# A change to a kernel

A Trainium2 kernel in raw Bass. Each change is traced through the code before it is run; then its result is given, and at the end why.

## The inputs

From the reference program:

~~~python
kernel_name = 'mk_perceiver_d2_seqx_r4_be68a6'
~~~

The reference program's inputs, by name, type and shape:

~~~text
x: float32 [16, 64, 256]
ctx_1024: float32 [16, 1601, 256]
mask_BxS2_bf0: bool [16, 1601]
L0_xattn_Wq: float32 [256, 256]
L0_xattn_bq: float32 [256]
L0_xattn_Wk: float32 [256, 256]
L0_xattn_bk: float32 [256]
L0_xattn_Wv: float32 [256, 256]
L0_xattn_bv: float32 [256]
L0_xattn_Wo: float32 [256, 256]
L0_xattn_bo: float32 [256]
L0_xattn_rel_k: float32 [5, 16]
L0_xattn_rel_v: float32 [5, 16]
L0_attn_W_q: float32 [256, 256]
L0_attn_W_dkv: float32 [256, 64]
L0_attn_W_uk: float32 [64, 256]
L0_attn_W_uv: float32 [64, 256]
L0_attn_W_o: float32 [256, 256]
L0_attn_ln_gamma: float32 [64]
L0_attn_ln_beta: float32 [64]
L0_ffn_router_w: float32 [8, 256]
L0_ffn_router_b: float32 [8]
L0_ffn_w_up: float32 [8, 512, 256]
L0_ffn_w_down: float32 [8, 256, 512]
L0_ffn_shared_w_up: float32 [1, 512, 256]
L0_ffn_shared_w_down: float32 [1, 256, 512]
L1_xattn_Wq: float32 [256, 256]
L1_xattn_bq: float32 [256]
L1_xattn_Wkv: float32 [256, 512]
L1_xattn_bkv: float32 [512]
L1_xattn_Wout: float32 [256, 256]
L1_xattn_bout: float32 [256]
L1_attn_norm_in_w: float32 [256]
L1_attn_conv_w: float32 [256, 1, 4]
L1_attn_conv_b: float32 [256]
L1_attn_q_w: float32 [256, 1024]
L1_attn_k_w: float32 [256, 1024]
L1_attn_v_w: float32 [256, 1024]
L1_attn_out_w: float32 [1024, 256]
L1_attn_alpha_w: float32 [256, 1024]
L1_attn_alpha_b: float32 [1024]
L1_attn_beta_w: float32 [256, 16]
L1_attn_beta_b: float32 [16]
L1_attn_head_norm_w: float32 [16, 64]
L1_attn_u1_w: float32 [256, 64]
L1_attn_u1_b: float32 [64]
L1_attn_u2_w: float32 [64, 256]
L1_attn_u2_b: float32 [256]
L1_attn_ff_norm_w: float32 [256]
L1_attn_ff_w1: float32 [256, 1024]
L1_attn_ff_w3: float32 [256, 1024]
L1_attn_ff_w2: float32 [1024, 256]
L1_ffn_w_gate: float32 [704, 256]
L1_ffn_w_up: float32 [704, 256]
L1_ffn_w_down: float32 [256, 704]
~~~

## The kernel

This version passes the check below. Parts that the changes do not touch are left out, as marked.

~~~python
import numpy as np
import concourse.bass as bass
from concourse import mybir
from contextlib import ExitStack
F32 = mybir.dt.float32
BF16 = mybir.dt.bfloat16
U8 = mybir.dt.uint8
ALU = mybir.AluOpType
ACT = mybir.ActivationFunctionType
AXX = mybir.AxisListType.X
B, S, D = 16, 64, 256
S2 = 1601
H, HD = 16, 16
NT = B * S // 128
KC = D // 128
NCH = -(-S2 // 128)
CHK = [min(128, S2 - 128 * c) for c in range(NCH)]
NKB = -(-S2 // 512)
KBS = [(S2 + n) // NKB for n in range(NKB)][::-1]
KB0 = [sum(KBS[:n]) for n in range(NKB)]
RT = 4
RR = 128 // RT
HPT = RR // HD
NPR = 8 // RT
NEG = -1.0e30
E_MOE, F_MOE = 9, 512
RD = 4
class Bank:
# ... lines 29 to 31 left out
    def use(self, bank):
        self.local[bank] += 1
        return bank, self.local[bank]
    def value(self, bank, local):
        return self.base[bank] + self.stride[bank] * self.step + local
def loop(nc, eng, count):
    return nc.Fori(0, count, engines=bass.OrderedEngineSet([eng.engine]), hint_back_edge=True)
class Persistent:
    def __init__(self, nc, ctx, c):
        def sb(name, shape, dt=F32):
            return ctx.enter_context(nc.sbuf_tensor(name, shape, dt))
# ... lines 43 to 51 left out
        self.PS = ctx.enter_context(nc.psum_tensor("banks", [128, 8, 512], F32))
# ... lines 53 to 103 left out
def cross_attention(nc, g, n, ctx_t, w, rel=None, mask=None):
    tag = f"x{n}_"
    with nc.cleanup_on_exit(), ExitStack() as ctx:
        def sb(name, shape, dt=F32):
            return ctx.enter_context(nc.sbuf_tensor(tag + name, shape, dt))
        def sem(name):
            return nc.alloc_semaphore(tag + name)
# ... lines 111 to 122 left out
        qT = sb("qT", [128, 2, B * S])
# ... lines 124 to 128 left out
        V = sb("V", [128, 2, H, 32])
        PT = sb("PT", [128, 3, H * S])
        ones = sb("ones", [128, 128], BF16)
        mx = sb("mx", [128, H // 2, NKB])
        nm = sb("nm", [128, RT, RR])
        nmb = sb("nmb", [128, NPR, 128], BF16)
# ... lines 135 to 156 stand in the diff
            mT8 = sb("mT8", [128, B * NCH], U8)
            kbias = sb("kbias", [128, B, NCH])
            kbs = sb("kbs", [128, 2, NCH])
            mrow8 = sb("mrow8", [128, B * S2], U8)
            mb = sb("mb", [128, S2], BF16)
            mfirst = sb("mfirst", [128, 1])
        w_in, ctx_in = sem("w_in"), [[sem(f"ctx_in{p}{k}") for k in range(NKB)] for p in range(2)]
        set_v, set_p, zero_p = sem("set_v"), sem("set_p"), sem("zero_p")
# ... lines 165 to 171 stand in the diff
        dve_passed, pool_passed = sem("dve_passed"), sem("pool_passed")
        tab_done, kbs_done, e_done, rv_done = sem("tab_done"), sem("kbs_done"), sem("e_done"), sem("rv_done")
        ot_out, on_done = sem("ot_out"), sem("on_done")
        bvx_done, bias_full, bias_out = sem("bvx_done"), sem("bias_full"), sem("bias_out")
        PJ, SC, OT = [g.P[0], g.P[5], g.P[6]], g.P[1:1 + RT], g.P[7]
        WS = H * S // RT
        UN = 4 * NKB
        NSET = 4 if rel else 1
        class Schedule:
            def __init__(self, bank, ahead, attend, tail):
                self.D = bank.use(0) if rel and ahead else None
                self.K = [[bank.use(1 + gg) for gg in (0, 1)] for _ in range(NKB)] if ahead else None
                self.NM = bank.use(0) if attend else None
                self.V = [bank.use(0) for _ in range(NCH)] if attend else None
                self.DEN, self.WO = (bank.use(1), bank.use(2)) if tail else (None, None)
# ... lines 187 to 213 left out
        C_DEN, U_DEN = 2, 2
        C_WO, U_WO = 5, 6
        def later(b, k=1):
            return not (isinstance(b, int) and b < k)
        def rows(r):
            return slice(RR * r, RR * r + RR)
        block = ctx.enter_context(nc.Block())
        @block.sync
        def _(sp):
            loads = [(wq[:, :, :, :], w["wq"]), (wk[:, :, :, :], w["wk"]), (wv[:, :, :], w["wv"]),
                     (wo[:, :, :], w["wo"]), (bq[:, :], w["bq"]), (bk[:, :], w["bk"]), (bv[:, :], w["bv"]),
# ... lines 225 to 231 stand in the diff
            if rel:
                loads += [(hmask[:, :], g.c["hmask8"])]
            assert len(loads) == NLOAD, len(loads)
            for dst, src in loads:
                sp.dma_start(dst, src).then_inc(w_in, 16)
# ... lines 237 to 240 left out
            with sp.Fori(0, B // 2 - 1) as i:
                for p in (0, 1):
                    for k in range(NKB):
                        sp.wait_ge(s_full, (2 * i + p) * NCH + -(-(KB0[k] + KBS[k]) // 128))
                        sp.dma_start(cT[:, p, :, KB0[k]:KB0[k] + KBS[k]],
                                     ctx_t[bass.ds(2 * i + p + 2, 1), :, :, KB0[k]:KB0[k] + KBS[k]]
                                     .rearrange("a p c n -> p (a c) n")).then_inc(ctx_in[p][k], 16)
        @block.gpsimd
        def _(pool):
            pool.memset(V[:, :, :, :], 0.0).then_inc(zero_p, 1)
            pool.memset(ones[:, :], 1.0).then_inc(set_p, 1)
            pool.wait_ge(zero_p, 1)
            pool.memset(V[:, :, :, 16:17], 1.0).then_inc(set_p, 1)
            def body(bank, plan, i, p, flags):
# ... lines 255 to 273 stand in the diff
                            pool.wait_ge(free[pb], bank.value(pb, use))
                        pool.sem_inc(pool_passed, 1)
                        pool.tensor_copy(kbf[:, :, KB0[k]:KB0[k] + KBS[k]], kT[:, 1 - p, :, KB0[k]:KB0[k] + KBS[k]])\
                            .then_inc(kbf_done, 1)
                if attend and rel:
                    pool.wait_ge(exp_done, NCH * b + 1)
                    if later(b):
                        pool.wait_ge(rv_done, b)
                    for j in range(RD):
                        pool.tensor_tensor(
                            Ej[:, j, :].rearrange("p (h q) -> p h q", h=H),
                            PT[:, 2, :].rearrange("p (h q) -> p h q", h=H),
# ... lines 286 to 291 stand in the diff
            ln_scalar(act, g, n)
            act.wait_ge(w_in, 16 * NLOAD)
            for u in range(4):
                t, gg = divmod(u, 2)
                act.wait_ge(q_full, u + 1)
                act.activation(qT[:, gg, 512 * t:512 * t + 512], g.P[u][:, :], ACT.Identity,
                               bias=bq[:, gg:gg + 1]).then_inc(q_out, 1)
            def body(bank, plan, i, p, flags):
                ahead, attend, tail = flags
                b = 2 * i + p
                if ahead:
                    if later(b):
                        act.wait_ge(s_full, NCH * b)
                        act.wait_ge(kbf_done, NKB * b)
                    for k in range(NKB):
                        for gg in range(2):
                            pb, use = plan.K[k][gg]
                            act.wait_ge(full[pb], bank.value(pb, use))
                            act.activation(kT[:, 1 - p, gg, KB0[k]:KB0[k] + KBS[k]], PJ[pb][:, 0:KBS[k]],
                                           ACT.Identity, bias=bk[:, gg:gg + 1]).then_inc(free[pb], 1)
                    if mask:
                        if attend:
                            act.wait_ge(max_read, UN * (b + 1))
                        act.activation(mb[:, None, :], mrow8[:, None, bass.ds(S2 * (b + 1), S2)], ACT.Copy, scale=mfirst[:, :])\
                           .then_inc(mb_done, 1)
                if attend:
                    if mask:
                        act.wait_ge(kbs_done, b + 1)
                    for c in range(NCH):
                        slot = 2 if c == 0 else c % 2
                        if c == 0:
                            if later(b):
                                act.wait_ge(av_done, NCH * b)
                                if rel:
                                    act.wait_ge(e_done, RD * b)
# ... lines 327 to 329 left out
                        bias = kbs[0:CHK[c], p, c:c + 1] if mask else 0.0
                        act.activation(PT[0:CHK[c], slot, :].rearrange("p (r x) -> p r x", r=RT),
                                       g.PS[0:CHK[c], 1:1 + RT, 0:WS], ACT.Exp,
                                       scale=HD ** -0.5, bias=bias).then_inc(exp_done, 1)
                    if rel:
# ... lines 335 to 337 left out
                    if later(b):
# ... lines 339 to 343 left out
        def _(dve):
            ln_vector(dve, g, n)
            dve.wait_ge(w_in, 16 * NLOAD)
            dve.memset(nm[:, :, :], 0.0).then_inc(set_v, 1)
            if rel:
# ... lines 349 to 351 left out
            if rel:
                dve.tensor_copy(rmaskb[:, :, :], rmask[:, :, :]).then_inc(set_v, 1)
                dve.tensor_tensor(rdk[:, :], relk[:, 0:RD], relk[:, RD:RD + 1].to_broadcast([128, RD]), ALU.subtract)\
                   .then_inc(tab_done, 1)
                dve.tensor_tensor(rdv[:, :, :], relv[:, 0:RD, :], relv[:, RD:RD + 1, :].to_broadcast([128, RD, 32]),
                                  ALU.subtract).then_inc(set_v, 1)
                dve.wait_ge(tab_done, 1)
                dve.tensor_tensor(Rd[:, :, :], rdk[:, :, None].to_broadcast([128, RD, 8]),
                                  hmask[:, None, :].to_broadcast([128, RD, 8]), ALU.mult).then_inc(set_v, 1)
# ... lines 361 to 365 left out
            dve.wait_ge(q_out, 4)
            def body(bank, plan, i, p, flags):
                ahead, attend, tail = flags
                b = 2 * i + p
                if ahead:
                    if later(b):
                        dve.wait_ge(s_full, NCH * b)
                    if mask:
                        if later(b):
                            dve.wait_ge(exp_done, NCH * b)
                        dve.sem_inc(dve_passed, 1)
                        dve.tensor_copy(kbs[:, 1 - p:2 - p, :], kbias[:, bass.ds(b + 1, 1), :]).then_inc(kbs_done, 1)
# ... lines 378 to 389 stand in the diff
                    dve.tensor_copy(qbf[:, :, :, :], qbd[:, 1 - p, :, :, :]).then_inc(qbf_done, 1)
                    if rel:
                        pb, use = plan.D
# ... lines 393 to 400 stand in the diff
                    dve.reciprocal(rec[:, :], PJ[pb][:, 0:4 * S]).then_inc(free[pb], 1)
                    dve.wait_ge(free[pb], bank.value(pb, use))
                    dve.tensor_tensor(oN[:, :, :], oT[:, :, :], rec[:, :].rearrange("p (j q) -> p j q", j=4), ALU.mult)\
                       .then_inc(on_done, 1)
                def add_output():
                    pb, use = plan.WO
                    dve.wait_ge(full[pb], bank.value(pb, use))
                    if not later(b, 2):
                        dve.wait_ge(bias_out, 2)
                    tile = i if p else i - 1
                    x = g.X[64 * (1 - p):64 * (1 - p) + 64, bass.ds(tile, 1), :]
                    dve.tensor_tensor(x, x, PJ[pb][64 * (1 - p):64 * (1 - p) + 64, None, 0:D], ALU.add)\
                       .then_inc(free[pb], 1)
                def maximum(u):
                    kb, k = divmod(u, 4)
                    dve.wait_ge(max_full, UN * (b + 1) + u + 1)
                    dve.reduce_max(mx[:, H0[k]:H0[k] + 3:2, kb], g.PS[:, 5:7, 0:KBS[kb]], AXX).then_inc(max_read, 1)
                if attend:
                    pb, use = plan.NM
                    dve.wait_ge(full[pb], bank.value(pb, use))
                    dve.tensor_tensor(nmb[:, :, :], PJ[pb][:, None, 0:128].to_broadcast([128, NPR, 128]),
                                      pmask[:, :, None].to_broadcast([128, NPR, 128]), ALU.mult).then_inc(free[pb], 1)
                for c in range(NCH) if attend else ():
                    pb, use = plan.V[c]
                    dve.wait_ge(full[pb], bank.value(pb, use))
                    if later(b) or c >= 2:
                        dve.wait_ge(av_done, NCH * b + (c - 1 if c >= 2 else 0))
                    dve.tensor_copy(V[0:CHK[c], c % 2, :, 0:HD],
                                    PJ[pb][0:CHK[c], 0:D].rearrange("p (h d) -> p h d", h=H)).then_inc(free[pb], 1)
# ... lines 430 to 437 left out
                if ahead:
                    for u in range(UN) if not attend else ():
                        maximum(u)
                    dve.wait_ge(max_read, UN * (b + 2))
                    if attend:
                        pb, use = plan.NM
                        dve.wait_ge(full[pb], bank.value(pb, use))
                    dve.tensor_reduce(nm[:, :, 0:NPR], mx[:, :, :].rearrange("p (r j) k -> p r j k", r=RT), AXX, ALU.max,
                                      negate=True).then_inc(nm_done, 1)
                    if not attend:
# ... lines 448 to 453 left out
                if tail and not attend:
# ... lines 455 to 458 left out
        def _(pe):
            ln_tensor(pe, g, n)
            pe.wait_ge(w_in, 16 * NLOAD)
            xnt_ready(pe, g, n)
            for u in range(4):
                t, gg = divmod(u, 2)
                for c in range(KC):
                    last = pe.matmul(g.P[u][:, :], wq[:, c, gg, :], g.XNT[:, c, 512 * t:512 * t + 512],
                                     start=c == 0, stop=c == KC - 1)
                last.then_inc(q_full, 1)
            pe.wait_ge(bvx_done, 2 if rel else 1)
# ... lines 470 to 474 left out
            pe.wait_ge(q_out, 4)
            def body(bank, plan, i, p, flags):
                ahead, attend, tail = flags
                b = 2 * i + p
                def take(where):
                    pb, use = where
                    if not (isinstance(bank.value(pb, use), int) and bank.value(pb, use) <= 1):
                        pe.wait_ge(free[pb], bank.value(pb, use) - 1)
# ... lines 483 to 486 left out
                def maximum(u):
                    kb, k = divmod(u, 4)
                    keys = slice(KB0[kb], KB0[kb] + KBS[kb])
                    if u == 0:
                        pe.wait_ge(qbf_done, b + 2)
                        if rel:
                            pe.wait_ge(dxb_done, 2 * (b + 2))
                        if mask:
                            pe.wait_ge(mb_done, b + 2)
                        for pb, use in plan.K[NKB - 1]:
                            pe.wait_ge(free[pb], bank.value(pb, use))
                    if k == 0:
                        pe.wait_ge(kbf_done, NKB * (b + 1) + kb + 1)
                    if tail and u in (U_DEN, U_WO):
                        pb, use = plan.DEN if u == U_DEN else plan.WO
                        pe.wait_ge(free[pb], bank.value(pb, use))
                    if u:
                        pe.wait_ge(max_read, UN * (b + 1) + u)
                    more = rel and kb == 0
                    for x in (0, 1) if mask else ():
                        r = (H0[k] + 2 * x) // 2
                        pe.matmul(g.P[5 + x][:, 0:KBS[kb]], ones[rows(r), :], mb[rows(r), keys], start=True, stop=False,
                                  skip_group_check=True)
                    for x in (0, 1):
                        r, gg = divmod(H0[k] + 2 * x, 2)
                        last = pe.matmul(g.P[5 + x][:, 0:KBS[kb]], qbf[rows(r), gg, :, :].rearrange("p i q -> p (i q)"),
                                         kbf[rows(r), gg, keys], start=not mask, stop=not more, skip_group_check=True)
                    for jj in (0, 1) if more else ():
                        for x in (0, 1):
                            hp = H0[k] + 2 * x
                            last = pe.matmul(g.P[5 + x][:, 0:128], Dxb[:, jj, 128 * hp:128 * hp + 128], rmaskb[:, jj, :],
                                             start=False, stop=jj == 1, skip_group_check=True)
                    last.then_inc(max_full, 1)
                def denominators():
                    pb = take(plan.DEN)
                    if ahead:
                        pe.wait_ge(max_read, UN * (b + 1) + U_DEN)
                    pe.wait_ge(ot_out, b)
                    pe.matmul(PJ[pb][:, 0:4 * S], selden[:, :], oT[:, :, :].rearrange("p j q -> p (j q)"),
                              start=True, stop=True).then_inc(full[pb], 1)
                def output():
                    pb = take(plan.WO)
                    if ahead:
                        pe.wait_ge(max_read, UN * (b + 1) + U_WO)
                    pe.wait_ge(on_done, b)
                    for j in range(4):
                        last = pe.matmul(PJ[pb][64 * (1 - p):64 * (1 - p) + 64, 0:D], oN[:, j, :], wo[:, j, :],
                                         start=j == 0, stop=j == 3)
                    last.then_inc(full[pb], 1)
                def attend_values(c):
                    pe.wait_ge(exp_done, NCH * b + c + 1)
                    pb, use = plan.V[c]
                    pe.wait_ge(free[pb], bank.value(pb, use))
                    if c == 0 and later(b):
# ... lines 541 to 544 left out
                    for h in range(H):
                        r = 32 * (h % 4)
                        last = pe.matmul(OT[r:r + 32, S * (h // 4):S * (h // 4) + S], V[0:CHK[c], c % 2, h, :],
                                         PT[0:CHK[c], slot, S * h:S * h + S], start=c == 0 and h < 4,
                                         stop=c == NCH - 1 and not rel, skip_group_check=True)
                    last.then_inc(av_done, 1)
                def scores(c):
                    if c or later(b):
                        pe.wait_ge(exp_done, NCH * b + c)
                    more = rel and c == 0
                    for r in range(RT):
                        pe.matmul(SC[r][0:CHK[c], 0:WS], ones[rows(r), 0:CHK[c]],
                                  nmb[rows(r), :, :].rearrange("p j q -> p (j q)"), start=True, stop=False, skip_group_check=True)
                    for gg in (0, 1):
                        for r in range(RT):
                            last = pe.matmul(SC[r][0:CHK[c], HPT * S * gg:HPT * S * gg + HPT * S],
# ... lines 561 to 580 stand in the diff
                    for k in range(NKB):
                        context_in(k, 1)
                        for gg in range(2):
                            pb = take(plan.K[k][gg])
                            for c in range(KC):
                                last = pe.matmul(PJ[pb][:, 0:KBS[k]], wk[:, c, gg, :],
# ... lines 587 to 589 left out
                if attend:
                    pe.wait_ge(nm_done, b + 1)
                    pb = take(plan.NM)
                    for r in range(RT):
                        last = pe.matmul(PJ[pb][rows(r), 0:128], nm[:, r, :], g.ident[:, :], start=True, stop=True)
                    last.then_inc(full[pb], 1)
                    for c in range(NCH):
                        pb = take(plan.V[c])
                        for cc in range(KC):
                            last = pe.matmul(PJ[pb][0:CHK[c], 0:D], cT[:, p, cc, 128 * c:128 * c + CHK[c]],
                                             wv[:, cc, :], start=cc == 0, stop=cc == KC - 1)
                        last.then_inc(full[pb], 1)
                        if ahead and c in EARLY:
                            maximum(EARLY[c])
                        if c == 0:
# ... lines 605 to 611 stand in the diff
                        if ahead and c in LATE:
                            maximum(LATE[c])
                        if tail and c == C_DEN:
                            denominators()
                        if tail and c == C_WO:
                            output()
                    attend_values(NCH - 1)
                    if rel:
                        pe.wait_ge(e_done, RD * (b + 1))
                        for j in range(RD):
                            for r in range(4):
                                ej = Ej[:, j, :].rearrange("p (k r q) -> p r k q", r=4, q=S)[:, r]
                                last = pe.matmul(OT[32 * r:32 * r + 32, 0:4 * S], rdv[:, j, :], ej,
                                                 start=False, stop=j == RD - 1, skip_group_check=True)
                        last.then_inc(rv_done, 1)
                for u in range(UN) if ahead and not attend else ():
                    maximum(u)
                if tail and not attend:
# ... lines 630 to 634 left out
def latent_attention(nc, g, n, w):
    tag = f"l{n}_"
    with nc.cleanup_on_exit(), ExitStack() as ctx:
        def sb(name, shape, dt=F32):
            return ctx.enter_context(nc.sbuf_tensor(tag + name, shape, dt))
        def sem(name):
            return nc.alloc_semaphore(tag + name)
# ... lines 642 to 653 left out
        qT, kT = sb("qT", [128, KC, B * S]), sb("kT", [128, KC, B * S])
# ... lines 655 to 660 left out
        V = sb("V", [128, 2, 8, 32])
# ... lines 662 to 666 left out
        p_full, q_out, lat_out = sem("p_full"), sem("q_out"), sem("lat_out")
# ... lines 668 to 672 left out
        qbd_done, v_done = sem("qbd_done"), sem("v_done")
# ... lines 674 to 698 left out
        def later(b, k=1):
            return not (isinstance(b, int) and b < k)
        block = ctx.enter_context(nc.Block())
        @block.sync
        def _(sp):
            for dst, src in ((wq[:, :, :], w["W_q"]), (wd[:, :, :], w["W_dkv"]), (wuk[:, :], w["W_uk"]),
# ... lines 705 to 707 left out
                sp.dma_start(dst, src).then_inc(w_in, 16)
        @block.gpsimd
        def _(pool):
            pool.wait_ge(w_in, 16 * NL)
            pool.wait_ge(q_out, NT)
# ... lines 713 to 715 left out
            def body(i, p, ahead, attend):
                b = 2 * i + p
                if ahead:
                    if later(b):
                        pool.wait_ge(s_full, b)
                    pool.tensor_tensor(
                        qbd[:, 1 - p, :, :].rearrange("p c (h q) -> p c h q", h=8),
                        qT[:, :, None, bass.ds(S * (b + 1), S)].to_broadcast([128, KC, 8, S]),
                        hmask[:, None, :, None].to_broadcast([128, KC, 8, S]), ALU.mult).then_inc(qbd_done, 1)
                    if later(b):
                        pool.wait_ge(av_full, b)
                    pool.tensor_tensor(V[:, 1 - p, :, :].rearrange("p n (o d) -> p n o d", o=2),
                                       vn[:, bass.ds(b + 1, 1), :].rearrange("p a (n o d) -> p (a n) o d", o=2, d=HD),
# ... lines 729 to 731 left out
        def _(act):
            ln_scalar(act, g, n)
            act.wait_ge(w_in, 16 * NL)
            for t in range(NT):
                act.wait_ge(p_full, t + 1)
                act.activation(qn[:, t, :], g.P[t][:, 0:D], ACT.Copy).then_inc(q_out, 1)
# ... lines 738 to 746 left out
            for k in range(8):
                act.wait_ge(t_full, k + 1)
                dst = qT if k < 4 else kT
                act.activation(dst[:, :, 256 * (k % 4):256 * (k % 4) + 256],
                               g.P[k][:, :].rearrange("p (c n) -> p c n", c=KC), ACT.Copy).then_inc(t_out, 1)
            def body(i, p, ahead, attend):
                b = 2 * i + p
                if attend:
                    act.wait_ge(tr_full, b + 1)
                    if later(b):
# ... lines 757 to 762 left out
                if attend:
                    act.wait_ge(av_full, b + 1)
                    if later(b):
# ... lines 766 to 770 left out
        def _(dve):
            ln_vector(dve, g, n)
            for t in range(NT):
                dve.wait_ge(q_out, t + 1)
# ... lines 775 to 799 left out
            def body(i, p, ahead, attend):
                b = 2 * i + p
                if ahead:
# ... lines 803 to 809 left out
                    dve.reduce_max(m[:, :], x, AXX).then_inc(step, 1)
# ... lines 811 to 813 left out
                    dve.reduce_sum(den[:, :], x, AXX).then_inc(step, 1)
# ... lines 815 to 824 left out
        def _(pe):
# ... lines 826 to 836 left out
            pe.wait_ge(q_out, NT)
# ... lines 838 to 870 left out
            def body(i, p, ahead, attend):
                b = 2 * i + p
                if ahead:
                    pe.wait_ge(qbd_done, b + 2)
# ... lines 875 to 902 left out
NR = 8
FC = F_MOE // 128
def moe(nc, g, n, w):
    tag = f"e{n}_"
    with nc.cleanup_on_exit(), ExitStack() as ctx:
        def sb(name, shape, dt=F32):
            return ctx.enter_context(nc.sbuf_tensor(tag + name, shape, dt))
        def sem(name):
            return nc.alloc_semaphore(tag + name)
# ... lines 912 to 932 left out
        def _(sp):
            for dst, src in ((wr[:, :, :], w["wr"]), (br[:, :], w["br"]), (tri[:, :, :], g.c["tri"])):
                sp.dma_start(dst, src).then_inc(w_in, 16)
            def load(q, e):
                sp.dma_start(wu[:, q, :, :], w["up"][bass.ds(e, 1)].rearrange("a p c n -> p (a c) n")).then_inc(wu_in[q], 16)
                sp.dma_start(wd[:, q, :, :], w["down"][bass.ds(e, 1)].rearrange("a p c n -> p (a c) n")).then_inc(wd_in[q], 16)
# ... lines 939 to 961 left out
        def _(dve):
# ... lines 963 to 968 left out
            dve.reduce_max(m[:, :], pr[:, :, :], AXX).then_inc(acc, 1)
# ... lines 970 to 1062 left out
    link(dve.tensor_reduce(am, src, AXX, ALU.max, apply_absolute_value=True))
# ... lines 1064 to 1080 left out
def fp4_mlp(nc, g, n, w):
    tag = f"f{n}_"
    with nc.cleanup_on_exit(), ExitStack() as ctx:
        def sb(name, shape, dt=F32):
            return ctx.enter_context(nc.sbuf_tensor(tag + name, shape, dt))
        def sem(name):
            return nc.alloc_semaphore(tag + name)
# ... lines 1088 to 1116 left out
        def later(t, k=1):
            return not (isinstance(t, int) and t < k)
# ... lines 1119 to 1168 left out
        def _(dve):
# ... lines 1170 to 1180 left out
            def body(t, ahead):
# ... lines 1182 to 1195 left out
                quantize(dve, step, base + 2, (signs, PIECES + 2 + 2 * t + (1 if ahead else 0)),
                         blocks(h[:, :]), blocks(hq[:, 0:I4]), buf,
                         (lambda: dve.wait_ge(th_full, 2 * t)) if later(t) else None)
# ... lines 1199 to 1269 left out
        self.sem, self.names, self.at = sem, list(names), 0
# ... lines 1271 to 1274 left out
        self.at = (self.at + 1) % len(self.names)
        ins.then_inc(self.sem, 1)
def delta_rule(nc, g, n, w):
    tag = f"d{n}_"
    with nc.cleanup_on_exit(), ExitStack() as ctx:
        def sb(name, shape, dt=F32):
            return ctx.enter_context(nc.sbuf_tensor(tag + name, shape, dt))
        def sem(name):
            return nc.alloc_semaphore(tag + name)
# ... lines 1284 to 1290 left out
        idq = sb("idq", [128, S])
# ... lines 1292 to 1297 left out
        at = sb("at", [128, 2, HP, S])
# ... lines 1299 to 1303 left out
        X, XT = XX[:, 0], XX[:, 1]
# ... lines 1305 to 1308 left out
        V = sb("V", [128, 2, HP, DK])
# ... lines 1310 to 1332 left out
        PE = Steps(sem("pe_steps"), ["qT", "kT", "kbT"] + [f"D{f}" for f in F] + [f"M0{f}" for f in F]
# ... lines 1334 to 1339 left out
        AC = Steps(sem("act_steps"), ["qT", "kbT"]
# ... lines 1341 to 1362 left out
        def _(sp):
# ... lines 1364 to 1370 left out
            for dst, src in loads:
                sp.dma_start(dst, src).then_inc(w_in, 16)
# ... lines 1373 to 1375 left out
        def _(pool):
# ... lines 1377 to 1380 left out
            def tile(t, first):
# ... lines 1382 to 1384 left out
                for l in range(LV - 1):
                    m = 1 << l
                    nb = S // (2 * m)
                    for f in F:
                        pool.wait_ge(DV.sem, DV.reached(f"T{l + 1}", t))
# ... lines 1390 to 1490 left out
        def _(dve):
# ... lines 1492 to 1510 left out
            dve.tensor_copy(idqb[:, :], idq[:, :]).then_inc(setup, 1)
# ... lines 1512 to 1621 left out
        def _(pe):
# ... lines 1623 to 1695 left out
            def levels(t, first):
                def after(steps, name):
                    pe.wait_ge(steps.sem, steps.reached(name, t))
                    pe.sem_inc(pe_passed, 1)
# ... lines 1700 to 1730 left out
                for l in range(LV):
                    for f in F:
# ... lines 1733 to 1742 left out
                        PE.mark(heads(g.P[2 + f], lambda r, hp: C[l][r, f, hp, :],
                                      lambda r, hp: idq[r, :] if l == 0 else Y[r, f, hp, :] if l == 1 else X[r, f, hp, :],
                                      start=False, stop=True, skip_group_check=True), f"Y{l}{f}")
# ... lines 1746 to 1789 left out
def gated_mlp(nc, g, n, w):
    tag = f"g{n}_"
    with nc.cleanup_on_exit(), ExitStack() as ctx:
        def sb(name, shape, dt=F32):
            return ctx.enter_context(nc.sbuf_tensor(tag + name, shape, dt))
        def sem(name):
            return nc.alloc_semaphore(tag + name)
# ... lines 1797 to 1809 left out
        def _(sp):
            for dst, src in ((w1[:, :, :], w["w1"]), (w3[:, :, :], w["w3"]), (w2[:, :, :], w["w2"]), (fw[:, :], w["fw"])):
                sp.dma_start(dst, src).then_inc(w_in, 16)
# ... lines 1813 to 1854 left out
        def _(pe):
# ... lines 1856 to 1864 left out
            for th in (0, 1):
                for fc in range(FFC):
                    k = FFC * th + fc
                    for bank, wt, full in ((k % 2, w1, h1_full), (2 + k % 2, w3, h3_full)):
                        if k >= 2:
                            pe.wait_ge(h_out, k - 1)
                        for c in range(KC):
                            last = pe.matmul(g.P[bank], wt[:, c, 128 * fc:128 * fc + 128], g.XNT[:, c, 512 * th:512 * th + 512],
# ... lines 1873 to 1882 left out
def _chunked(w):
    k, m = w.shape
    return np.ascontiguousarray(w.reshape(k // 128, 128, m).transpose(1, 0, 2))
def _tiled(w):
    w = w.reshape(w.shape[:-1] + (RT, 2, HPT, HD))
    return np.ascontiguousarray(np.moveaxis(w, -3, -4).reshape(w.shape[:-4] + (2, 128)))
def _spread(w):
    out = np.zeros((4, 32, 4) + w.shape[1:], w.dtype)
    out[:, 0:HD] = np.moveaxis(w.reshape((4, 4, HD) + w.shape[1:]), 0, 2)
    return out.reshape((128, 4) + w.shape[1:])
def _attention_weights(wq, bq, wk, bk, wv, bv, wo, bo):
    return {
        "wq": _tiled(_chunked(wq)), "wk": _tiled(_chunked(wk)), "wv": _chunked(wv), "wo": _spread(wo),
        "bq": np.ascontiguousarray(_tiled(bq).T), "bk": np.ascontiguousarray(_tiled(bk).T),
        "bv": _spread(bv), "bo": np.tile(bo[None], (128, 1)),
    }
def _constants():
    p = np.arange(128)
    rel = np.clip(p[:, None] - np.arange(S)[None], -2, 2) + 2
# ... lines 1902 to 1907 stand in the diff
        sibling[:, lv] = (p[:, None] % S) >> lv == (i[None] >> lv) - 1
# ... lines 1909 to 1915 stand in the diff
        "causal": np.where(np.arange(S)[None] <= p[:, None] % S, 0.0, NEG),
        "tri": np.tile(np.tril(np.ones((NR, NR)), -1)[None], (128, 1, 1)),
        "eps6": np.full((128, 1), 1e-6), "bones": (p[:, None] // 64 == p[None] // 64) / 64.0,
        "bdm": p[:, None] // 64 == np.arange(2)[None], "dm": idq,
        "cm": -sibling, "cos": np.cos(angles), "sin": np.sin(angles),
    }
    c = {k: np.ascontiguousarray(v).astype(np.float32) for k, v in c.items()}
    return c | {"pm": sibling.astype(bool)}
def _arrays(i):
# ... lines 1925 to 1933 left out
    a["rel_k"] = np.tile(rk.T, (128 // HD, 1))
    relv = np.zeros((128, RD + 1, 32), rv.dtype)
    relv[:, :, 0:HD] = rv[None]
    a["rel_v"] = relv
    v4 = np.zeros((4, 32, 1), rv.dtype)
    v4[:, 0:HD, 0] = rv[None, RD]
# ... lines 1940 to 1945 left out
    a["la_gamma"], a["la_beta"] = (np.tile(i["L0_attn_ln_" + k][None], (128, 1)) for k in ("gamma", "beta"))
    up = np.concatenate([i["L0_ffn_w_up"], i["L0_ffn_shared_w_up"]])
    down = np.concatenate([i["L0_ffn_w_down"], i["L0_ffn_shared_w_down"]])
    a["mo_up"] = up.transpose(0, 2, 1).reshape(E_MOE, KC, 128, F_MOE).transpose(0, 2, 1, 3)
    a["mo_down"] = down.transpose(0, 2, 1).reshape(E_MOE, FC, 128, D).transpose(0, 2, 1, 3)
    a["mo_wr"] = _chunked(i["L0_ffn_router_w"].T)
    a["mo_br"] = np.tile(i["L0_ffn_router_b"][None], (128, 1))
    p5 = {k[8:]: v for k, v in i.items() if k.startswith("L1_attn_")}
    def columns(v):
        return np.moveaxis(v.reshape((KC, 128) + v.shape[1:]), 0, 1)
    a["db_qk"] = np.stack([_chunked(p5["q_w"]), _chunked(p5["k_w"])], 2)
# ... lines 1957 to 1960 left out
    a["db_u2b"], a["db_bb"] = np.tile(p5["u2_b"][None], (128, 1)), np.tile(p5["beta_b"][None], (128, 1))
    a["db_nw"], a["db_cb"], a["db_fw"] = columns(p5["norm_in_w"]), columns(p5["conv_b"]), columns(p5["ff_norm_w"])
    a["db_cw"] = columns(p5["conv_w"][:, 0])
    a["db_ab"], a["db_hnw"] = p5["alpha_b"].reshape(HP, 128).T, p5["head_norm_w"].reshape(HP, 128).T
    gu = np.zeros((2, IC * 128, D), i["L1_ffn_w_gate"].dtype)
    gu[0, :I4], gu[1, :I4] = i["L1_ffn_w_gate"], i["L1_ffn_w_up"]
    a["fp_gu"] = gu.reshape(2 * IC, 128, D).transpose(1, 0, 2)
    a["fp_down"] = np.pad(i["L1_ffn_w_down"], ((0, 0), (0, IP - I4))).reshape(KC, 128, IP).transpose(1, 0, 2)
    m = i["mask_BxS2_bf0"]
    mt = np.zeros((B, NCH * 128), bool)
# ... lines 1971 to 1975 left out
    return {k: np.ascontiguousarray(v) for k, v in a.items()}
def build_program(nc, i, out):
    def group(prefix):
        return {k[len(prefix):]: v for k, v in i.items() if k.startswith(prefix)}
    with ExitStack() as ctx:
        g = Persistent(nc, ctx, group("c_"))
        load_x(nc, g, i["x"])
        cross_attention(nc, g, 0, i["ctx"], group("xa0_"), rel={"k": i["rel_k"], "v": i["rel_v"], "v4": i["rel_v4"]})
        latent_attention(nc, g, 1, group("la_"))
        moe(nc, g, 2, group("mo_"))
        cross_attention(nc, g, 3, i["ctx"], group("xa1_"), mask={"T": i["mask_T"], "row": i["mask_row"]})
# ... lines 1987 to 1990 left out
def kernel(**inputs):
    import concourse.bacc as bacc
    from concourse.bass_utils import run_bass_kernel_spmd
    arrays = _arrays({k: np.asarray(v) for k, v in inputs.items()})
# ... lines 1995 to 1999 left out
    y = np.asarray(r.results[0]["out"])
    return y.transpose(1, 0, 2).reshape(B, S, D)
~~~

## The check

Each version is built for the chip and then run in the instruction-level simulator with its race detector on. The run must end, and the outputs must be finite and agree with the reference within bounds. A version can fail by a data race, a semaphore race, a deadlock, NaN or inf, wrong values, a read of memory that it has not written, or a refusal by the build. The simulator fills memory that was never written with NaN and refuses most reads of bytes that still belong to an earlier tile. The race detector takes semaphore waits and drains, with what follows from them, as order. Queue order serves between TensorE's matmuls and transposes, except in the row-tile case below; on another engine it does not order a compute instruction's write after an earlier compute instruction's read, whatever the distance. It also counts as data races, when nothing orders them, two engines on one PSUM bank and 32-partition quadrant, reads included; two matmuls from different row tiles of one tiling mode into one bank and quadrant; and two Pool instructions in which different Q7 cores both read or both write the same 16 partitions, the cores being counted from each operand's start partition. A wait on an engine's compute instruction covers its earlier compute instructions. Most reads of SBUF or PSUM bytes last written under another tensor's name are refused, padding included.

## Change 1, to the kernel above

~~~diff
--- before.py
+++ after.py
@@ -135,22 +135,25 @@
         oT = sb("oT", [128, 4, S])
         rec = sb("rec", [128, 4 * S])
         oN = sb("oN", [128, 4, S])
-        NLOAD = 18 if rel else 14
+        NLOAD = 20 if rel else 14
         if rel:
             hmask = sb("hmask", [128, 8])
             relk = sb("relk", [128, RD + 1])
             rdk = sb("rdk", [128, RD])
             Rd = sb("Rd", [128, RD, 8])
-            qs = sb("qs", [128, 2, S])
+            qs = sb("qs", [128, 2, 2, 128])
             relv = sb("relv", [128, RD + 1, 32])
             rdv = sb("rdv", [128, RD, 32])
             rv4 = sb("rv4", [128, 1])
             rmask = sb("rmask", [128, 2, 128])
             rmaskb = sb("rmaskb", [128, 2, 128], BF16)
             kmask = sb("kmask", [128, RD, S])
-            idq = sb("idq", [128, S])
+            idq = sb("idq", [128, 2, S])
+            idq8 = sb("idq8", [128, 8])
+            selj = sb("selj", [128, RD])
+            Dj = sb("Dj", [128, 2, H, RD])
             Ds = sb("Ds", [128, 2, H])
-            Dx = sb("Dx", [128, 2, 2, H * S])
+            Dx = sb("Dx", [128, 2, 2, H * 8])
             Dxb = sb("Dxb", [128, 2, H * S], BF16)
             Ej = sb("Ej", [128, RD, H * S])
         if mask:
@@ -165,7 +168,7 @@
         full = [sem("proj_full"), sem("pair_full0"), sem("pair_full1")]
         free = [sem("proj_free"), sem("pair_free0"), sem("pair_free1")]
         q_full, q_out = sem("q_full"), sem("q_out")
-        qs_done, qbd_done, qbf_done = sem("qs_done"), sem("qbd_done"), sem("qbf_done")
+        qs_done, ds_done, qbd_done, qbf_done = sem("qs_done"), sem("ds_done"), sem("qbd_done"), sem("qbf_done")
         dx_done, dxb_done, kbf_done = sem("dx_done"), sem("dxb_done"), sem("kbf_done")
         max_full, max_read, nm_done, mb_done = sem("max_full"), sem("max_read"), sem("nm_done"), sem("mb_done")
         s_full, exp_done, av_done = sem("s_full"), sem("exp_done"), sem("av_done")
@@ -225,7 +228,8 @@
                      (bo[:, :], w["bo"]), (hmt[:, :], g.c["hmt"]), (pmask[:, :], g.c["pmask"]), (selden[:, :], g.c["selden"])]
             if rel:
                 loads += [(relk[:, :], rel["k"]), (relv[:, :, :], rel["v"]), (rv4[:, :], rel["v4"]),
-                          (rmask[:, :, :], g.c["rmask"]), (kmask[:, :, :], g.c["kmask"]), (idq[:, :], g.c["idq"])]
+                          (rmask[:, :, :], g.c["rmask"]), (kmask[:, :, :], g.c["kmask"]), (idq[:, :, :], g.c["idqr"]),
+                          (idq8[:, :], g.c["idq8"]), (selj[:, :], g.c["selj"])]
             if mask:
                 loads += [(mT8[:, :], mask["T"]), (mrow8[:, :], mask["row"].to_broadcast([128, B * S2])),
                           (mfirst[:, :], g.c["mfirst"])]
@@ -255,19 +259,28 @@
                 ahead, attend, tail = flags
                 b = 2 * i + p
                 if ahead:
+                    if rel:
+                        if later(b, 0):
+                            pool.wait_ge(ds_done, b + 1)
+                        for gg in (0, 1):
+                            pool.tensor_copy(qs[:, gg, :, :].rearrange("p a (t j q) -> p (a t) j q", t=4, j=RD),
+                                             qT[:, gg, S * (b + 1):S * (b + 1) + S].rearrange("p (n q) -> p n q", q=8)[:, :, None, :]
+                                             .to_broadcast([128, 8, RD, 8])).then_inc(qs_done, 1)
                     if attend:
                         pool.wait_ge(max_full, UN * (b + 1))
                     if rel:
-                        pb, use = plan.D
-                        pool.wait_ge(free[pb], bank.value(pb, use))
+                        pool.wait_ge(ds_done, b + 2)
                         if later(b):
                             pool.wait_ge(s_full, NCH * (b - 1) + 1)
+                        pool.tensor_tensor(
+                            Dx[:, 1 - p, :, :].rearrange("p j (h q) -> p (j h) q", h=H),
+                            Ds[:, :, :].rearrange("p j h -> p (j h)")[:, :, None].to_broadcast([128, 2 * H, 8]),
+                            idq8[:, None, :].to_broadcast([128, 2 * H, 8]), ALU.mult).then_inc(dx_done, 1)
                         for jj in (0, 1):
-                            for dst, done in ((Dx[:, 1 - p, jj, :], dx_done), (Dxb[:, jj, :], dxb_done)):
-                                pool.tensor_tensor(
-                                    dst.rearrange("p (h q) -> p h q", h=H),
-                                    Ds[:, jj, :, None].to_broadcast([128, H, S]),
-                                    idq[:, None, :].to_broadcast([128, H, S]), ALU.mult).then_inc(done, 1)
+                            pool.tensor_tensor(
+                                Dxb[:, jj, :].rearrange("p (h q) -> p h q", h=H),
+                                Ds[:, jj, :, None].to_broadcast([128, H, S]),
+                                idq[:, jj, None, :].to_broadcast([128, H, S]), ALU.mult).then_inc(dxb_done, 1)
                     for k in range(NKB):
                         for gg in (0, 1):
                             pb, use = plan.K[k][gg]
@@ -286,6 +299,7 @@
                             kmask[:, j, None, :].to_broadcast([128, H, S]), ALU.mult).then_inc(e_done, 1)
             pool.wait_ge(set_p, 2)
             pool.wait_ge(w_in, 16 * NLOAD)
+            pool.wait_ge(q_out, 4)
             run(pool, body)
         @block.scalar
         def _(act):
@@ -378,12 +392,6 @@
                     dve.tensor_tensor(qbd[:, 1 - p, :, :, :],
                                       qT[:, :, None, bass.ds(S * (b + 1), S)].to_broadcast([128, 2, HPT, S]),
                                       hmt[:, None, :, None].to_broadcast([128, 2, HPT, S]), ALU.mult).then_inc(qbd_done, 1)
-                    if rel:
-                        if attend:
-                            pb, use = plan.D
-                            dve.wait_ge(max_full, UN * (b + 1))
-                        dve.sem_inc(dve_passed, 1)
-                        dve.tensor_copy(qs[:, :, :], qT[:, :, bass.ds(S * (b + 1), S)]).then_inc(qs_done, 1)
                     dve.wait_ge(qbd_done, b + 2)
                     if attend:
                         dve.wait_ge(max_full, UN * (b + 1))
@@ -393,8 +401,11 @@
                         dve.wait_ge(full[pb], bank.value(pb, use))
                         if attend:
                             dve.wait_ge(dxb_done, 2 * (b + 1))
-                        dve.tensor_copy(Ds[:, :, :], PJ[pb][:, 0:2 * H].rearrange("p (j h) -> p j h", j=2))\
-                           .then_inc(free[pb], 1)
+                        dve.tensor_tensor(Dj[:, :, :, :].rearrange("p a h j -> p a j h"),
+                                          PJ[pb][:, 0:2 * RD * H].rearrange("p (a j h) -> p a j h", a=2, j=RD),
+                                          selj[:, None, :, None].to_broadcast([128, 2, RD, H]), ALU.mult).then_inc(free[pb], 1)
+                        dve.wait_ge(free[pb], bank.value(pb, use))
+                        dve.reduce_sum(Ds[:, :, :], Dj[:, :, :, :], AXX).then_inc(ds_done, 1)
                 def denominators():
                     pb, use = plan.DEN
                     dve.wait_ge(full[pb], bank.value(pb, use))
@@ -561,20 +572,24 @@
                                              kT[rows(r), p, gg, 128 * c:128 * c + CHK[c]],
                                              qbd[rows(r), p, gg, :, :].rearrange("p i q -> p (i q)"),
                                              start=False, stop=not more, skip_group_check=True)
-                    for jj in (0, 1) if more else ():
-                        for r in range(RT):
-                            last = pe.matmul(SC[r][0:CHK[c], 0:WS], rmask[:, jj, :], Dx[:, p, jj, WS * r:WS * r + WS],
-                                             start=False, stop=jj == 1, skip_group_check=True)
+                    for n8 in range(2 * RT) if more else ():
+                        jj, turn = divmod(n8, RT)
+                        for t in range(RT):
+                            r = (t + turn) % RT
+                            out = SC[r][:, 0:WS].rearrange("p (h a t q) -> p h a t q", h=4, a=2, t=4)[:, :, jj, t]
+                            last = pe.matmul(out, rmask[rows(t), jj, :], Dx[rows(t), p, jj, 32 * r:32 * r + 32]
+                                             .rearrange("p (h q) -> p h q", h=4), start=False, stop=n8 == 2 * RT - 1,
+                                             skip_group_check=True)
                     last.then_inc(s_full, 1)
                 if ahead:
                     if rel:
                         pb = take(plan.D)
-                        pe.wait_ge(qs_done, b + 2)
-                        for jp in (0, 1):
+                        pe.wait_ge(qs_done, 2 * (b + 2))
+                        for jj in (0, 1):
                             for gg in range(2):
-                                out = PJ[pb][64 * jp:64 * jp + 64, 0:2 * H].rearrange("p (j r g i) -> p g j r i", j=2, r=RT, g=2)
-                                last = pe.matmul(out[:, gg], qs[:, gg, :],
-                                                 Rd[:, jp:RD:2, :].rearrange("p j (r i) -> p j r i", r=RT), start=True, stop=True)
+                                out = PJ[pb][:, RD * H * jj:RD * H * jj + RD * H].rearrange("p (j r g i) -> p g j r i", j=RD, r=RT, g=2)
+                                last = pe.matmul(out[:, gg], qs[:, gg, jj, :],
+                                                 Rd[:, :, :].rearrange("p j (r i) -> p j r i", r=RT), start=True, stop=True)
                         last.then_inc(full[pb], 1)
                     if attend:
                         pe.wait_ge(max_read, UN * (b + 1))
@@ -605,7 +620,7 @@
                             pb, use = plan.NM
                             pe.wait_ge(free[pb], bank.value(pb, use))
                             if rel:
-                                pe.wait_ge(dx_done, 2 * (b + 1))
+                                pe.wait_ge(dx_done, b + 1)
                         scores(c)
                         if c:
                             attend_values(c - 1)
@@ -1902,6 +1917,8 @@
     half = np.arange(HR, dtype=np.float32) / np.float32(HR)
     angles = (p[:, None] % S).astype(np.float32) * (np.float32(1) / np.float32(10000) ** half)[None]
     idq = p[:, None] % S == np.arange(S)[None]
+    row_j, row_q = p // 8 % RD, np.stack([32 * jj + p // 32 * 8 + p % 8 for jj in (0, 1)], 1)
+    row_rel = np.clip(p[None, None] - row_q[:, :, None], -2, 2) + 2
     sibling = np.zeros((128, LV, S // 2))
     for lv in range(LV):
         i = np.arange(S).reshape(-1, 2, 1 << lv)[:, 1].reshape(-1)
@@ -1909,7 +1926,8 @@
     c = {
         "ident": np.eye(128), "hmt": p[:, None] % RR // HD == np.arange(HPT)[None], "pmask": p[:, None] % RR == np.arange(NPR)[None], "mfirst": np.where(p[:, None] % RR == 0, NEG, 0.0),
         "selden": p[:, None] == 32 * (p[None] // 32) + HD,
-        "rmask": np.stack([np.concatenate([(rel == 2 * jj + jp).T for jp in (0, 1)], 0) for jj in (0, 1)], 1),
+        "rmask": row_rel == row_j[:, None, None], "idqr": row_q[:, :, None] == np.arange(S)[None, None],
+        "idq8": p[:, None] % 8 == np.arange(8)[None], "selj": row_j[:, None] == np.arange(RD)[None],
         "kmask": np.stack([rel == j for j in range(RD)], 1),
         "idq": idq,
         "hmask8": p[:, None] // HD == np.arange(8)[None],
~~~

### Trace

1. The hunks in order.
   - NLOAD goes from 18 to 20 for rel. qs becomes [128,2,2,128], idq [128,2,S] and Dx [128,2,2,128]. idq8, selj and Dj are new.
   - New semaphore ds_done.
   - Loads: idq now comes from "idqr", and idq8 and selj are added.
   - Pool: it now writes qs (two copies per body) and waits on ds_done. Dx is one product per body, and Dxb stays at two.
   - Pool prologue: adds a wait on q_out 4.
   - DVE: the qs copy is removed with its max_full wait and its sem_inc on dve_passed. The Ds copy becomes a product into Dj plus reduce_sum.
   - PE scores(0): the rel term becomes 32 row-sliced matmuls into SC banks.
   - PE D step: four 128-partition outputs, with a qs_done target of 2*(b+2). The dx_done target becomes b+1.
   - Constants: rmask is redefined, and idqr, idq8 and selj are added.

2. Loads. The old rel count of 18 includes hmask, relk, relv, rv4, rmask, kmask and idq, so 11 are common. The new count is 11 + 9 = 20, which equals NLOAD. Pool waits `w_in, 16 * NLOAD` before its body, so idq, idq8 and selj are present.
   Space: Dx falls from 16 KiB to 2 KiB per partition, while qs, idq, Dj and the rest grow by under 4 KiB. The total shrinks.

3. qs writes. The view "p a (t j q) -> p (a t) j q" has a stride 128 and t stride 32. With t=4, 4*32 = 128, so the merge is legal. Column t*32+j*8+q of half jj receives query 32*jj+8*t+q, which matches row_q.
   - The source uses `qT[:, gg, S * (b + 1):S * (b + 1) + S]`, while the other printed sites with a running b use bass.ds. Whether a start:stop slice with an expression in i is an accepted form is left open here. How the builder subtracts the two ends is not printed, so nothing rests on it.
   - qT readiness: `pool.wait_ge(q_out, 4)` stands before run.

4. Can Pool overwrite qs while PE still reads it?
   - b=-1: later(-1,0) is false, and there is no earlier reader.
   - b=0: the wait is ds_done 1, set by the b=-1 reduce_sum. That follows full[0], which follows the PE matmuls on qs.
   - b=7: the wait is ds_done 8, from body 6. The chain is the same.
   - Counts: qs_done after body b is 2*(b+2), which is what PE waits for. The order holds, and it also separates Pool's own writes from body to body.

5. D matmul. The output is 128 partitions by 64 columns per jj. "(j r g i)" with 4*4*2*2 = 64 fits, and the rhs is [128,4,4,2]. The four matmuls with start=True use disjoint columns and each is a whole group, so cleared bits lose nothing. All contract over 128 rows and use one tile position.

6. Dj and Ds. The DVE product has one PSUM input (PJ) and one SBUF input (selj), which is legal. The output strides are a 64, j 1, h 4. selj keeps j = p//8%4. The next line waits `free[pb]` at D's own value, which completes the product before reduce_sum reads Dj over the last axis.
   - Is the next body's Dj write ordered after the previous reduce_sum read? DVE waits dxb_done 2*(b+1). Pool raised that after its `ds_done` wait of body b-1 at value b+1, which is the reduce_sum itself. Ordered.
   - The same dxb_done wait covers Pool's reads of Ds, since Dx is issued before both Dxb products and a wait covers earlier instructions of the engine.

7. Removed DVE waits. max_full protected PE reads of qbf, and `dve.wait_ge(max_full, UN * (b + 1))` still stands after the qbd_done wait. The qs write it also preceded has moved to Pool and is covered by step 4. No printed line waits on dve_passed.

8. Dx and Dxb on Pool. Dx[1-p] was last read by scores(0) of body b-1, and s_full NCH*(b-1)+1 covers that. Dxb was last read by the maxima before max_full UN*(b+1). dx_done after body b-1 is b+1, which equals the new PE target. No cycle shows: Pool's qs copy needs only earlier ds_done values.

9. Values of the relative term. SC[r] columns split as (h=4, a=2, t=4, q=8) = 256 = WS. The row slice t of Dx holds (j, q8), and rmask at that row marks keys whose clipped distance to row_q equals j. The sum over 32 rows is the old term restricted to the 8 queries written. Dxb with idqr and the new rmaskb contracts the full 128 rows consistently.

10. Banks and row tiles in scores(0). First the existing accesses: `ones[rows(r), ...]` and `kT[rows(r), ...]` write SC[r] from row tile r only, so each bank has one row tile. The old term contracted all 128 partitions, a different tiling mode. The new loop gives:
   - n8=0 (turn 0): t0→SC[0], t1→SC[1], t2→SC[2], t3→SC[3].
   - n8=1 (turn 1): t0→SC[1], t1→SC[2], t2→SC[3], t3→SC[0].
   - n8=4 (jj=1, turn 0): t0→SC[0], after t1 wrote it at n8=3.
   - n8=7: t0→SC[3], t3→SC[2].

   The tile row comes from the operands' start partition, 32*t, and the tile is 32 rows by 128 columns throughout. At n8=1, row tile 0 writes SC[1], all four quadrants, and row tile 1 wrote SC[1] three matmuls earlier.

11. Does anything order those two? Between `for n8` and `last.then_inc(s_full, 1)` there is no wait and no increment. Queue order does not serve across row tiles. Disjoint columns do not help either: the Trainium skill's page "PSUM — Partial Sum Buffer" says different row tiles may not access one bank at the same time, and reports collisions or silently wrong sums when they do. The rotation only keeps neighbouring matmuls in different banks, which is spacing and not order.
   As a contrast, maximum(u) also sends different row tiles into banks 5 and 6 as k changes. There each change stands behind `pe.wait_ge(max_read, UN * (b + 1) + u)`, whose DVE read followed the earlier matmuls. The new loop has no counterpart.

12. Weighing. Counts, shapes, constants and the Pool/DVE hand-offs close. The unordered writes of row tiles 0 and 1 into SC[1] occur in the first scores(0) of body 0, on every schedule. The slice in step 3 is a lesser doubt about the build. The forecast is a data race on a PSUM bank across row tiles.

Verdict before the run: it fails with a data race (chance of passing: 14 in 100).

### Result

The version failed with a data race.

~~~text
PsumBankConflict: PSUM bank conflict (core 0): PE WRITE(banks) and the earlier PE WRITE(banks) both use PSUM bank 2, partitions 0-31, and nothing orders them: the earlier instruction is PE instruction #136 and engine PE is only synchronized with PE instructions through #120. PSUM collision: two Tensor Engine matmuls from different row tiles (stationary operands at SBUF partitions 32 and 0, tiling mode 32x128) write the same PSUM bank quadrant (partitions 0-127 and 0-127) without ordering. The PE array runs different row tiles of one tiling mode concurrently; on trn2 this is NRT error 1004 (PSUM_COLLISION) at 4 or more fp32 columns per matmul and silently wrong sums at 1-2 columns.
Prior Instruction I-3362 :  PE Matmult out=[dt.float32@banks_set+1032:[[4096, 128], [64, 4], [1, 8]]] in=[dt.float32@x0_Dx_set+16416:[[512, 32], [1, 32]], dt.float32@x0_rmask_set+8192:[[256, 32], [1, 128]]] start_tensor_calc=False stop_tensor_calc=False tile_size=(32, 128) tile_position=(32, 0) 
Current Instruction I-3365 :  PE Matmult out=[dt.float32@banks_set+1024:[[4096, 128], [64, 4], [1, 8]]] in=[dt.float32@x0_Dx_set+32:[[512, 32], [1, 32]], dt.float32@x0_rmask_set:[[256, 32], [1, 128]]] start_tensor_calc=False stop_tensor_calc=False tile_size=(32, 128) tile_position=(0, 0) 
~~~

## Trying a fix

Steps 10 and 11 found this. I-3362 is row tile 32 (t=1) writing `SC[1]`, bank 2, at turn 0. I-3365 is row tile 0 writing that bank at turn 1. Every later change of `turn` needs a PE completion wait too; grouping both jj under one turn leaves three.

~~~diff
--- before.py
+++ after.py
@@ -171,4 +171,5 @@
         qs_done, ds_done, qbd_done, qbf_done = sem("qs_done"), sem("ds_done"), sem("qbd_done"), sem("qbf_done")
         dx_done, dxb_done, kbf_done = sem("dx_done"), sem("dxb_done"), sem("kbf_done")
+        turn_done = sem("turn_done")
         max_full, max_read, nm_done, mb_done = sem("max_full"), sem("max_read"), sem("nm_done"), sem("mb_done")
         s_full, exp_done, av_done = sem("s_full"), sem("exp_done"), sem("av_done")
@@ -574,5 +575,7 @@
                                              start=False, stop=not more, skip_group_check=True)
                     for n8 in range(2 * RT) if more else ():
-                        jj, turn = divmod(n8, RT)
+                        turn, jj = divmod(n8, 2)
+                        if turn and jj == 0:
+                            pe.wait_ge(turn_done, (RT - 1) * b + turn)
                         for t in range(RT):
                             r = (t + turn) % RT
@@ -581,4 +584,6 @@
                                              .rearrange("p (h q) -> p h q", h=4), start=False, stop=n8 == 2 * RT - 1,
                                              skip_group_check=True)
+                        if jj == 1 and turn < RT - 1:
+                            last.then_inc(turn_done, 1)
                     last.then_inc(s_full, 1)
                 if ahead:
~~~

Each bank changes row tile only behind a wait on the last matmul of the previous turn, which covers the earlier ones. Turn 0 keeps the tile of the `kT` matmuls. Each attend body adds three increments, matching `(RT - 1) * b + turn`, and each increment follows the wait before it. One more semaphore is used. The remaining risk is a fault in the Pool or DVE hand-offs, or in the values, that the first stop hid. Chance of passing: 84 in 100.

The patched version passed the check.

The run confirms that the three waits on `turn_done` order the row tiles and that the change's other hunks pass with them; the patched version was not run on a chip. The patch cures the fault. It keeps the compact `Dx` and the four row tiles of a turn, and gives up overlap between turns. Each wait holds all four row tiles, and one semaphore is added. No other place shows a need for mending.

## Why change 1 failed

The deciding rule is on the Trainium skill's page "PSUM — Partial Sum Buffer" and in the message: two row tiles of one tiling mode may not write one bank and quadrant unordered.

Before the change, each SC[r] took row-tiled writes from row tile r only, and its relative term used all 128 rows.

A chip can be harmed: each matmul writes 32 fp32 columns, and that page measured error 1004 from 4 columns up.

The trace in hindsight. Steps 10 and 11 decided it, with the table of row tiles against banks and the absence of any wait.

Step 3 left open whether `S * (b + 1):S * (b + 1) + S` builds. The failing version reached the simulator, so that doubt is settled for the builder.

The patched version keeps the `ds_done` hand-off, the Dj product and the `dx_done` target of steps 4, 6 and 8, so its pass bears them out together, though none was tested alone. Step 11's contrast with `maximum` rests partly on H0, which is left out.

To carry over. When a TensorE contraction is cut into row tiles, tabulate row tile against PSUM bank and 32-partition quadrant over the whole loop. Any bank and quadrant written by two row tiles of one tiling mode needs an order between the writes, such as a wait on the earlier one, since rotation and disjoint columns give no order.
